# Loading the K projection weight through fp32 staging buffers on the SP queue, with the cast to bf16 on ScalarE

A Trainium2 kernel in raw Bass for eight cores, reviewed for correctness before it was run.

## The reference

~~~python
import numpy as np
import jax
import jax.numpy as jnp
def _softmax(x, axis=-1):
    return jax.nn.softmax(x, axis=axis)
def _gelu(x):
    return jax.nn.gelu(x, approximate=True)
def _silu(x):
    return jax.nn.silu(x)
def _sigmoid(x):
    return jax.nn.sigmoid(x)
def _layernorm(x, axis=-1, eps=1e-5):
    m = jnp.mean(x, axis=axis, keepdims=True)
    v = jnp.var(x, axis=axis, keepdims=True)
    return (x - m) / jnp.sqrt(v + eps)
def _scatter_add(tgt, idx, src, axis=0):
    return tgt.at[idx].add(src)
def _segment_sum(src, seg, n):
    return jax.ops.segment_sum(src, seg, n)
kernel_name = 'mk_adaln_d1_jaxref_1024_ee6137'
def setup_inputs(seed: int = 0):
    np.random.seed(seed)
    _w = jnp.asarray
    def _L0_attn_setup():
        import math
        import jax, jax.numpy as jnp
        import numpy as np
        EMB = 1024
        HEADS = 16
        HEAD_DIM = EMB // HEADS
        def _srms_norm(x, eps=1e-12):
            dtype = x.dtype
            xf = x.astype(jnp.float32)
            scale = 1.0 / math.sqrt(x.shape[-1])
            n = jnp.linalg.norm(xf * scale, axis=-1, keepdims=True)
            return (xf / jnp.maximum(n, eps)).astype(dtype)
        key = jax.random.key(seed)
        ks = jax.random.split(key, 6)
        b, l = (4, 4096)
        x = jax.random.normal(ks[0], (b, l, EMB), dtype=jnp.float32)
        std = math.sqrt(2.0 / (EMB + EMB))
        Wq = jax.random.normal(ks[1], (EMB, EMB), dtype=jnp.float32) * std
        Wk = jax.random.normal(ks[2], (EMB, EMB), dtype=jnp.float32) * std
        Wv = jax.random.normal(ks[3], (EMB, EMB), dtype=jnp.float32) * std
        Wu = jax.random.normal(ks[4], (EMB, EMB), dtype=jnp.float32) * std
        Wo = jax.random.normal(ks[5], (EMB, EMB), dtype=jnp.float32) * std
        return {'x': x, 'Wq': Wq, 'Wk': Wk, 'Wv': Wv, 'Wu': Wu, 'Wo': Wo}
    _L0_attn_in = _L0_attn_setup()
    def _L0_ffn_setup():
        import jax, jax.numpy as jnp
        import numpy as np
        QMAX = 127.0
        EPS = 1e-08
        def _quantize_per_token(x):
            amax = jnp.clip(jnp.max(jnp.abs(x), axis=-1, keepdims=True), EPS, None)
            scale = amax / QMAX
            x_q = jnp.clip(jnp.round(x / scale), -128, 127)
            return (x_q, scale)
        def _quantize_per_channel(w):
            amax = jnp.clip(jnp.max(jnp.abs(w), axis=-1, keepdims=True), EPS, None)
            scale = amax / QMAX
            w_q = jnp.clip(jnp.round(w / scale), -128, 127)
            return (w_q, scale)
        key = jax.random.key(seed)
        k1, k2, k3 = jax.random.split(key, 3)
        B, S, DIN, DOUT = (8, 4096, 1024, 1024)
        x = jax.random.normal(k1, (B, S, DIN), dtype=jnp.float32)
        weight = jax.random.normal(k2, (DOUT, DIN), dtype=jnp.float32) * 0.02
        bias = jax.random.normal(k3, (DOUT,), dtype=jnp.float32)
        return {'x': x, 'weight': weight, 'bias': bias}
    _L0_ffn_in = _L0_ffn_setup()
    _L0_c = _w((lambda *s: np.random.randn(*s).astype(np.float32) * 0.05)(8, 1024))
    _L0_wmod = _w((lambda *s: np.random.randn(*s).astype(np.float32) * 0.05)(1024, 6 * 1024) * (1024 ** -0.5))
    _d = {
        "L0_attn_x": _L0_attn_in["x"],
        "L0_attn_Wq": _L0_attn_in["Wq"],
        "L0_attn_Wk": _L0_attn_in["Wk"],
        "L0_attn_Wv": _L0_attn_in["Wv"],
        "L0_attn_Wu": _L0_attn_in["Wu"],
        "L0_attn_Wo": _L0_attn_in["Wo"],
        "L0_ffn_weight": _L0_ffn_in["weight"],
        "L0_ffn_bias": _L0_ffn_in["bias"],
        "L0_c": _L0_c,
        "L0_wmod": _L0_wmod,
    }
    _x0 = _d["L0_attn_x"]
    _d["L0_attn_x"] = jax.random.normal(jax.random.fold_in(jax.random.key(seed), 1), (8, 2048, 1024), dtype=_x0.dtype)
    del _x0
    return _d
def reference(L0_attn_x, L0_attn_Wq, L0_attn_Wk, L0_attn_Wv, L0_attn_Wu, L0_attn_Wo, L0_ffn_weight, L0_ffn_bias, L0_c, L0_wmod):
    def _L0_attn_ref(x, Wq, Wk, Wv, Wu, Wo):
        import math
        import jax, jax.numpy as jnp
        import numpy as np
        EMB = 1024
        HEADS = 16
        HEAD_DIM = EMB // HEADS
        def _srms_norm(x, eps=1e-12):
            dtype = x.dtype
            xf = x.astype(jnp.float32)
            scale = 1.0 / math.sqrt(x.shape[-1])
            n = jnp.linalg.norm(xf * scale, axis=-1, keepdims=True)
            return (xf / jnp.maximum(n, eps)).astype(dtype)
        b, l, d = x.shape
        h, hd = (HEADS, HEAD_DIM)
        scale = math.sqrt(hd)
        def proj(W):
            return jnp.einsum('bld,ed->ble', x, W).reshape(b, l, h, hd).transpose(0, 2, 1, 3)
        q = jax.nn.relu(proj(Wq)) / scale
        k = jax.nn.relu(proj(Wk)) / scale
        v = proj(Wv)
        u = jax.nn.silu(proj(Wu))
        kv = jnp.einsum('bhlk,bhlv->bhkv', k, v)
        out = jnp.einsum('bhlk,bhkv->bhlv', q, kv)
        out = _srms_norm(out) * u
        out = out.transpose(0, 2, 1, 3).reshape(b, l, d)
        return jnp.einsum('bld,ed->ble', out, Wo)
    def _L0_ffn_ref(x, weight, bias):
        import jax, jax.numpy as jnp
        import numpy as np
        QMAX = 127.0
        EPS = 1e-08
        def _quantize_per_token(x):
            amax = jnp.clip(jnp.max(jnp.abs(x), axis=-1, keepdims=True), EPS, None)
            scale = amax / QMAX
            x_q = jnp.clip(jnp.round(x / scale), -128, 127)
            return (x_q, scale)
        def _quantize_per_channel(w):
            amax = jnp.clip(jnp.max(jnp.abs(w), axis=-1, keepdims=True), EPS, None)
            scale = amax / QMAX
            w_q = jnp.clip(jnp.round(w / scale), -128, 127)
            return (w_q, scale)
        B, S, DIN = x.shape
        w_q, w_scale = _quantize_per_channel(weight.astype(jnp.float32))
        x_flat = x.reshape(-1, DIN).astype(jnp.float32)
        x_q, x_scale = _quantize_per_token(x_flat)
        out = jnp.matmul(x_q, w_q.T) * x_scale * w_scale.T
        out = out.reshape(B, S, -1) + bias
        return out.astype(x.dtype)
    x = L0_attn_x
    mod = (_silu(L0_c) @ L0_wmod).reshape(L0_c.shape[0], 6, 1, -1)
    sa, ca, ga, sb, cb, gb = (mod[:, 0], mod[:, 1], mod[:, 2], mod[:, 3], mod[:, 4], mod[:, 5])
    ga = (2 * (ga >= 0) - 1) * jnp.maximum(jnp.abs(ga), 0.25)
    gb = (2 * (gb >= 0) - 1) * jnp.maximum(jnp.abs(gb), 0.25)
    h = _layernorm(x, axis=-1) * (1 + ca) + sa
    x = x + ga * _L0_attn_ref(h, L0_attn_Wq, L0_attn_Wk, L0_attn_Wv, L0_attn_Wu, L0_attn_Wo)
    h = _layernorm(x, axis=-1) * (1 + cb) + sb
    x = x + gb * _L0_ffn_ref(h, L0_ffn_weight, L0_ffn_bias)
    return x
~~~

## The kernel before

This version passed the check below.

~~~python
import math
import numpy as np
import concourse.bass as bass
import concourse.mybir as mybir
from concourse.bass_utils import run_bass_kernel_spmd
F32 = mybir.dt.float32
BF16 = mybir.dt.bfloat16
F16 = mybir.dt.float16
AF = mybir.ActivationFunctionType
ALU = mybir.AluOpType
AX = mybir.AxisListType.X
D = 1024
T = 2048
NT = 4
NG = 16
NC = 8
HALF = 1536.0
UP = 1024.0
XR = 5
SR = 3
class Queue:
    def __init__(self, nc, name):
        self.sem = nc.alloc_semaphore("s_" + name)
        self.items = []
        self.n = 0
    def do(self, fn, *after, inc=True):
        self.items.append(([t for t in after if t is not None], fn, self.sem if inc else None, 1))
        if inc:
            self.n += 1
        return (self.sem, self.n)
    def dma(self, slot, out, in_, *after, add=False):
        slot.n += 16
        how = {"accum_op": ALU.add} if add else {}
        self.items.append(([t for t in after if t is not None],
                           lambda e: e.dma_start(out=out, in_=in_, **how), slot.sem, 16))
        return (slot.sem, slot.n)
    def emit(self, eng):
        seen = {}
        for after, fn, sem, step in self.items:
            need = {}
            for s, v in after:
                if v > need.get(s.name, (s, 0))[1]:
                    need[s.name] = (s, v)
            for s, v in need.values():
                if v > seen.get(s.name, 0):
                    eng.wait_ge(s, v)
                    seen[s.name] = v
            if fn is None:
                continue
            ins = fn(eng)
            if sem is not None:
                ins.then_inc(sem, step)
class Slot:
    def __init__(self, nc, name):
        self.sem = nc.alloc_semaphore("d_" + name)
        self.n = 0
def build_nc():
    nc = bass.Bass("TRN2", target_bir_lowering=False,
                   detect_race_conditions=False)
    def dram(name, shape, dt=F32, kind="ExternalInput"):
        return nc.dram_tensor(name, shape, dt, kind=kind)
    d_x = dram("x_tm", [T, D])
    d_w = {w: dram(w, [128, 2, NC, 512]) for w in ("wv", "wq", "wu")}
    d_w["wk"] = dram("wk", [128, NC, D])
    d_wo = dram("wo", [128, NC, D])
    d_fw = dram("ffn_w", [128, NC, D])
    d_fb = dram("ffn_b", [128, NC])
    d_cr = dram("c_row", [1, D])
    d_wa = dram("wmod_a", [128, NC, 2 * D])
    d_wb = dram("wmod_b", [128, 4, NC, D])
    d_rows = dram("rows", [6, D], kind="Internal")
    d_idb = dram("ident_bf", [128, 128], BF16)
    d_idh = dram("ident_h", [128, 128], F16)
    d_blk = dram("blocks_bf", [128, 128], BF16)
    d_out = dram("out_tm", [T, D], kind="ExternalOutput")
    BASE, CAP = 17440, 229368
    size = {F32: 4, BF16: 2, F16: 2}
    cur = [BASE]
    def sb(name, shape, dt=F32, at=None):
        nbytes = int(np.prod(shape[1:])) * size[dt]
        off = cur[0] if at is None else at
        if at is None:
            cur[0] = off + ((nbytes + 31) // 32) * 32
        assert off + nbytes <= CAP, f"SBUF overflow: {name} {off + nbytes - CAP}"
        return nc.alloc_sbuf_tensor_at(name, list(shape), dt, offset=off)
    h1_at = cur[0]
    h1 = sb("h1", [128, NT, NC, 512], BF16)
    wk_at = cur[0]
    wk = sb("wk_s", [128, NC, D], BF16)
    wv_at = cur[0]
    wv = sb("wv_s", [128, 2, NC, 512], BF16)
    wq_at = cur[0]
    wq = sb("wq_s", [128, 2, NC, 512], BF16)
    wu = sb("wu_s", [128, 2, NC, 512], BF16)
    wo = sb("wo_s", [128, NC, D], BF16)
    stage_at = cur[0]
    stage = [sb(f"stage{j}", [128, 2048]) for j in range(SR)]
    silr = sb("silr", [128, D])
    row_g = sb("row_g", [128, D])
    row_cb = sb("row_cb", [128, D])
    row_sb = sb("row_sb", [128, D])
    row_gbb = sb("row_gbb", [128, D])
    xr = [sb(f"xr{j}", [128, D]) for j in range(XR)]
    tmp_at = cur[0]
    xh = [sb(f"xh{j}", [128, D], BF16) for j in range(4)]
    kT = [sb(f"kT{j}", [128, D], BF16) for j in range(4)]
    vT = [sb(f"vT{j}", [128, D], BF16) for j in range(4)]
    tmp_end = cur[0]
    wa = [sb(f"wa{j}", [128, 2048], at=wq_at + 8192 * j) for j in range(NC)]
    xe = {g: sb(f"xe{g}", [128, D], at=h1_at + 16384 + 4096 * (g - 5)) for g in (5, 6, 7)}
    kT1 = [sb(f"kT1{j}", [128, D], BF16, at=h1_at + 24576 + 2048 * j) for j in range(4)]
    c_row = sb("c_row", [1, D], at=tmp_at)
    id_b = sb("id_b", [128, 128], BF16)
    id_h = sb("id_h", [128, 128], F16)
    blk = sb("blk", [128, 128], BF16)
    bias_c = sb("bias_c", [128, NC])
    on_f = sb("on_f", [1, 128])
    mod_c = [sb(f"mod_c{v}", [128, NC]) for v in range(4)]
    id_f = sb("id_f", [128, 128])
    ws_t = sb("ws_t", [NC, 128])
    warm = sb("warm", [128, 1])
    sgn_c = sb("sgn_c", [128, NC])
    abs_c = sb("abs_c", [128, NC])
    gbb_c = sb("gbb_c", [128, NC])
    sa_c = sb("sa_c", [128, NC])
    ca_c = sb("ca_c", [128, NC])
    ca1 = sb("ca1", [128, NC])
    ws_c = sb("ws_c", [128, NC])
    wm_c = sb("wm_c", [128, NC])
    wr_c = sb("wr_c", [128, NC])
    cst = sb("cst", [128, 4])
    halfc, nhalf, mhalf, upc = (cst[:, j:j + 1] for j in range(4))
    bn6 = [sb(f"bn6_{j}", [128, 12]) for j in range(4)]
    mv = [sb(f"mv{j}", [128, 2]) for j in range(4)]
    rt = [sb(f"rt{j}", [128, 1]) for j in range(4)]
    nmr = [sb(f"nmr{j}", [128, 1]) for j in range(4)]
    b6 = [sb(f"b6_{j}", [128, 12]) for j in range(2)]
    m2 = [sb(f"m2_{j}", [128, 2]) for j in range(2)]
    s2 = [sb(f"s2_{j}", [128, 2]) for j in range(2)]
    sq = [sb(f"sq_{j}", [128, 1]) for j in range(2)]
    nm = [sb(f"nm_{j}", [128, 1]) for j in range(2)]
    ve = [sb(f"ve{j}", [128, 1]) for j in range(2)]
    r2 = [sb(f"r2_{j}", [128, 1]) for j in range(2)]
    am = [sb(f"am{j}", [128, 1]) for j in range(2)]
    xs = [sb(f"xs{j}", [128, 1]) for j in range(4)]
    rs = [sb(f"rs{j}", [128, 1]) for j in range(2)]
    kv_bd = sb("kv_bd", [128, NC, 128], BF16)
    fq = sb("fq", [128, NC, D], BF16, at=wk_at)
    q_s = sb("q_s", [128, NC, 512], BF16, at=wv_at)
    u_s = [sb("u_s0", [128, NC, 512], BF16, at=wv_at + 8192),
           sb("u_s1", [128, NC, 512], BF16, at=tmp_at + 8192)]
    wi = [sb(f"wi{j}", [128, D], F16, at=tmp_at + 2048 * j) for j in range(8)]
    xq = [sb(f"xq{j}", [128, D], F16, at=stage_at + 16384 + 2048 * j) for j in range(2)]
    xqT = [sb(f"xqT{j}", [128, NC, 128], BF16, at=stage_at + 20480 + 2048 * j) for j in range(2)]
    osq = [sb(f"osq{j}", [128, 512], BF16, at=tmp_at + 16384 + 1024 * j) for j in range(2)]
    rn = [sb(f"rn{j}", [128, 512], F32, at=tmp_at + 18432 + 2048 * j) for j in range(2)]
    scr = sb("scr", [128, D], BF16, at=tmp_at + 22528)
    assert tmp_at + 24576 <= tmp_end
    h2 = [sb(f"h2_{j}", [128, D], F32, at=stage_at + 4096 * j) for j in range(4)]
    pb = [nc.alloc_psum_tensor(f"pb{i}", [128, 512], F32) for i in range(8)]
    def bank16(i, dt=BF16):
        return pb[i][:].bitcast(dt)
    PE, DVE, ACT, POOL, SP = (Queue(nc, n) for n in ("pe", "dve", "act", "pool", "sp"))
    sl_x = {POOL: [Slot(nc, f"x{j}") for j in range(XR)],
            SP: [Slot(nc, f"xb{j}") for j in range(XR)]}
    sl_f = [Slot(nc, f"fill{j}") for j in range(NT)]
    sl_o = [Slot(nc, f"o{j}") for j in range(XR)]
    sl_y = [Slot(nc, f"y{j}") for j in range(4)]
    sl_z = [Slot(nc, f"z{j}") for j in range(3)]
    sl_s = [Slot(nc, f"st{j}") for j in range(SR)]
    sl_a = [Slot(nc, f"a{j}") for j in range(2 * NC)]
    sl_w = {(w, hf): Slot(nc, f"{w}{hf}") for w in ("wv", "wq", "wu") for hf in range(2)}
    sl_e = {g: Slot(nc, f"xe{g}") for g in (5, 6, 7)}
    sl_k8 = [Slot(nc, f"wk{dc}") for dc in range(NC)]
    sl_c = Slot(nc, "const")
    sl_r = Slot(nc, "crow")
    sl_p = [Slot(nc, f"put{k}") for k in range(6)]
    sl_g = [Slot(nc, f"get{k}") for k in range(6)]
    x_tok = {}
    x_free = {}
    def xbuf(g):
        return xe[g] if g in xe else xr[g % XR]
    def x_prev(g):
        return g - 2 * XR if g - XR in xe else g - XR
    def load_x(q, key, g, after):
        s = key % XR
        if key in xe:
            x_tok[key] = q.dma(sl_e[key], xe[key][:], bass.AP(d_x, g * 128 * D, [[D, 128], [1, D]]), *after)
            return
        x_tok[key] = q.dma(sl_x[q][s], xr[s][:],
                           bass.AP(d_x, g * 128 * D, [[D, 128], [1, D]]), *after)
    w_tok = {}
    def load_wk(dc):
        w_tok["wk", dc] = POOL.dma(sl_k8[dc], wk[:, dc], bass.AP(d_w["wk"], dc * D, [[NC * D, 128], [1, D]]))
    def load_w(w, dst, hf, *after):
        w_tok[w, hf] = POOL.dma(sl_w[w, hf], dst[:, hf],
                                bass.AP(d_w[w], hf * NC * 512,
                                        [[2 * NC * 512, 128], [512, NC], [1, 512]]), *after)
    st_tok = {}
    st_free = {}
    wa_free = {}
    stream = ([(d_wb, (v * NC + 2 * c) * D, 4 * NC * D) for v in range(3) for c in range(4)]
              + [(d_wo, 2 * c * D, NC * D) for c in range(4)]
              + [(d_wb, (3 * NC + 2 * c) * D, 4 * NC * D) for c in range(4)]
              + [(d_fw, 2 * c * D, NC * D) for c in range(4)])
    AT = {"ga": 0, "sb": 4, "cb": 8, "wo": 12, "gb": 16, "ffn": 20}
    def load_stage(n, *after):
        if n < len(stream):
            src, off, row = stream[n]
            st_tok[n] = SP.dma(sl_s[n % SR], stage[n % SR][:], bass.AP(src, off, [[row, 128], [1, 2048]]),
                               st_free.get(n - SR), wa_free[NC - 1], *after)
    def staged(n, t):
        st_free[n] = t
        load_stage(n + SR)
    t_cr = SP.dma(sl_r, c_row[:], d_cr.ap())
    wa_tok = {}
    first = {0: (0, 1), 1: (2, 3), 2: (4, 5), 3: (6,), 4: (7,)}
    for dc in range(NC):
        for g in first.get(dc, ()):
            load_x(SP, g, g, ())
        for k in range(2):
            wa_tok[dc, k] = SP.dma(sl_a[2 * dc + k], wa[dc][:, D * k:D * k + D],
                                   bass.AP(d_wa, (2 * dc + k) * D, [[NC * 2 * D, 128], [1, D]]))
        if dc == 0:
            SP.dma(sl_c, id_b[:], d_idb.ap())
            SP.dma(sl_c, id_h[:], d_idh.ap())
            SP.dma(sl_c, blk[:], d_blk.ap())
            t_const = SP.dma(sl_c, bias_c[:], d_fb.ap())
    t_ones = DVE.do(lambda e: e.memset(on_f[:], 1.0))
    t_half = DVE.do(lambda e: e.memset(halfc, HALF))
    t_half = DVE.do(lambda e: e.memset(nhalf, -HALF))
    t_up = DVE.do(lambda e: e.memset(upc, math.log(UP)))
    t_mh = DVE.do(lambda e: e.memset(mhalf, -0.5))
    t_kvz = DVE.do(lambda e: e.memset(kv_bd[:], 0.0))
    for hf in range(2):
        t = PE.do(lambda e, hf=hf: e.matmul(pb[4 + hf][:], on_f[0:1, :], c_row[:, 512 * hf:512 * hf + 512],
                                            start=True, stop=True), t_cr, t_ones)
        t_silr = ACT.do(lambda e, hf=hf: e.activation(out=silr[:, 512 * hf:512 * hf + 512], in_=pb[4 + hf][:],
                                                      func=AF.Silu), t)
    xh_tok = {}
    tp_tok = {}
    ev_tok = {}
    mod_tok = {}
    nm_tok = {}
    def stats(g):
        j = g % 4
        x = xbuf(g)
        for hf in range(2):
            t = DVE.do(lambda e, hf=hf: e.bn_stats(
                out=bn6[j][:, 6 * hf:6 * hf + 6], in_=x[:, 512 * hf:512 * hf + 512]), x_tok[g])
        t = DVE.do(lambda e: e.bn_aggr(out=mv[j][:], in_=bn6[j][:]), t, nm_tok.get(g - 4))
        t = POOL.do(lambda e: e.tensor_scalar(out=rt[j][:], in0=mv[j][:, 1:2], scalar1=1e-5, scalar2=None,
                                              op0=ALU.add), t, xh_tok.get(g - 4))
        t = POOL.do(lambda e: e.tensor_tensor(out=rt[j][:], in0=rt[j][:], in1=mhalf, op=ALU.pow), t, t_mh)
        nm_tok[g] = POOL.do(lambda e: e.tensor_scalar(
            out=nmr[j][:], in0=mv[j][:, 0:1], scalar1=rt[j][:, 0:1], scalar2=-1.0,
            op0=ALU.mult, op1=ALU.mult), t)
    def xhat(g):
        i, j = divmod(g, 4)
        x = xbuf(g)
        xh_tok[g] = x_free[g] = ACT.do(lambda e: e.activation(
            out=xh[j][:], in_=x[:], func=AF.Identity, scale=rt[j][:, 0:1], bias=nmr[j][:, 0:1]),
            nm_tok[g], tp_tok.get((i - 1, 3)), t_silr if g < 2 else None)
    def transp(i, c):
        bank = bank16(2 + c % 2)
        for d in range(2):
            dc = 2 * c + d
            for j in range(4):
                tp = PE.do(lambda e, d=d, dc=dc, j=j: e.transpose(
                    out=bank[:, 512 * d + 128 * j:512 * d + 128 * j + 128],
                    in_=xh[j][:, 128 * dc:128 * dc + 128], identity=id_b[:]),
                    xh_tok[4 * i + j], t_const,
                    ev_tok.get((i, 2 * c - 3)) if c >= 2 else ev_tok.get((i - 1, 2 * c + 5)),
                    inc=(d == 1 and j == 3))
        tp_tok[i, c] = tp
        if i == 0:
            t = ACT.do(lambda e: e.copy(
                out=h1[:, i, 2 * c:2 * c + 2],
                in_=bank.rearrange("p (c o) -> p c o", c=2)), tp)
            ev_tok[i, 2 * c] = ev_tok[i, 2 * c + 1] = t
            return
        for d in range(2):
            dc = 2 * c + d
            if i == 1 and c == 3:
                ev_tok[i, dc] = DVE.do(lambda e, d=d, dc=dc: e.tensor_scalar(
                    out=h1[:, i, dc], in0=bank[:, 512 * d:512 * d + 512], scalar1=ca1[:, dc:dc + 1],
                    scalar2=sa_c[:, dc:dc + 1], op0=ALU.mult, op1=ALU.add), tp, mod_tok[dc])
                continue
            ev_tok[i, dc] = ACT.do(lambda e, d=d, dc=dc: e.activation(
                out=h1[:, i, dc], in_=bank[:, 512 * d:512 * d + 512], func=AF.Identity,
                scale=ca1[:, dc:dc + 1], bias=sa_c[:, dc:dc + 1]), tp, mod_tok[dc],
                kv_tok.get((1, 3)) if i == 3 else None)
    ring = {"banks": [4, 5, 6], "n": 0, "free": {}}
    def take():
        b = ring["banks"][ring["n"] % len(ring["banks"])]
        ring["n"] += 1
        return b, ring["free"].get(b)
    def mm8(lhs, rhs, bank, *after, each=None):
        for dc in range(NC):
            t = PE.do(lambda e, dc=dc: e.matmul(pb[bank][:], lhs(dc), rhs(dc),
                                                start=(dc == 0), stop=(dc == NC - 1)),
                      *after, each(dc) if each else None, inc=(dc == NC - 1))
        return t
    b7 = [None]
    k_tok, v_tok, kv_tok = {}, {}, {}
    kp_tok, vp_tok = {}, {}
    def kbuf(i, j):
        return kT1[j] if i == 1 else kT[j]
    def kproj(i, hf, j):
        b, free = take()
        t = kp_tok[i] = mm8(lambda dc: h1[:, i, dc, 128 * j:128 * j + 128], lambda dc: wk[:, dc, 512 * hf:512 * hf + 512],
                            b, free, w_tok["wk", NC - 1], each=lambda dc: ev_tok[i, dc])
        k_tok[i, j] = ring["free"][b] = ACT.do(lambda e: e.activation(
            out=kbuf(i, j)[:, 512 * hf:512 * hf + 512], in_=pb[b][:], func=AF.Relu, scale=0.125),
            t, kv_tok.get((0 if i == 2 else i - 1, j)) if i != 1 else None)
    k_free, k_last = {}, {}
    k_six = list(zip((4, 5, 6, 0, 1, 7), [(hf, j) for hf in range(2) for j in range(4)]))
    def k_step(dc):
        for b, (hf, j) in k_six:
            k_last[b] = PE.do(lambda e, b=b, hf=hf, j=j: e.matmul(
                pb[b][:], h1[:, 0, dc, 128 * j:128 * j + 128], wk[:, dc, 512 * hf:512 * hf + 512],
                start=(dc == 0), stop=(dc == NC - 1)),
                ev_tok[0, dc], w_tok["wk", dc], t_silr, inc=(dc == NC - 1))
        if dc < NC - 1:
            return
        for b, (hf, j) in k_six:
            k_tok[0, j] = k_free[b] = ACT.do(lambda e, b=b, hf=hf, j=j: e.activation(
                out=kT[j][:, 512 * hf:512 * hf + 512], in_=pb[b][:], func=AF.Relu, scale=0.125), k_last[b])
        for b in ring["banks"]:
            ring["free"][b] = k_free[b]
        b7[0] = k_free[7]
    def vproj(i, hf, j):
        b, free = take()
        t = vp_tok[i] = mm8(lambda dc: h1[:, i, dc, 128 * j:128 * j + 128], lambda dc: wv[:, hf, dc],
                            b, free, w_tok["wv", hf])
        v_tok[i, j] = ring["free"][b] = ACT.do(lambda e: e.copy(
            out=vT[j][:, 512 * hf:512 * hf + 512], in_=pb[b][:]), t, kv_tok.get((i - 1, j)))
    def kvprod(i, j):
        for p in range(NC):
            t = PE.do(lambda e, p=p: e.matmul(
                pb[p // 4][:, 128 * (p % 4):128 * (p % 4) + 128],
                kbuf(i, j)[:, 128 * p:128 * p + 128], vT[j][:, 128 * p:128 * p + 128],
                start=(i == 0 and j == 0 and p % 4 == 0),
                stop=(i == NT - 1 and j == 3 and p % 4 == 3)),
                k_tok[i, j], v_tok[i, j], k_free[0], k_free[1], inc=(p == NC - 1))
        kv_tok[i, j] = t
    row_tok, col_tok = {}, {}
    fold_tok = [None]
    put_tok = {}
    def mod_piece(v, c):
        n = AT[("ga", "sb", "cb", "gb")[v]] + c
        s = stage[n % SR]
        for d in range(2):
            col_tok[v] = DVE.do(lambda e, d=d: e.scalar_tensor_tensor(
                out=s[:, D * d:D * d + D], in0=s[:, D * d:D * d + D], scalar=1.0, in1=silr[:],
                op0=ALU.mult, op1=ALU.mult, accum_out=mod_c[v][:, 2 * c + d:2 * c + d + 1]),
                st_tok[n], t_silr)
        staged(n, col_tok[v])
    def put(k, col, *after):
        put_tok[k] = POOL.dma(sl_p[k], bass.AP(d_rows, k * D, [[NC, 128], [1, NC]]), col[:], *after)
    def get(k, row, *after):
        row_tok[k] = POOL.dma(sl_g[k], row[:], bass.AP(d_rows, k * D, [[0, 128], [1, D]]),
                              put_tok[k], *after)
    def mod_fin(v):
        m = mod_c[v]
        t = col_tok[v]
        if v == 2:
            t = DVE.do(lambda e: e.tensor_scalar_add(out=m[:], in0=m[:], scalar1=1.0), t)
        elif v != 1:
            t1 = DVE.do(lambda e: e.tensor_scalar(out=sgn_c[:], in0=m[:], scalar1=0.0, scalar2=2.0,
                                                  op0=ALU.is_ge, op1=ALU.mult), t)
            t = DVE.do(lambda e: e.scalar_tensor_tensor(out=abs_c[:], in0=sgn_c[:], scalar=1.0, in1=m[:],
                                                        op0=ALU.subtract, op1=ALU.mult), t1)
            t = DVE.do(lambda e: e.tensor_scalar_max(out=abs_c[:], in0=abs_c[:], scalar1=0.25), t)
            t = DVE.do(lambda e: e.scalar_tensor_tensor(out=m[:], in0=sgn_c[:], scalar=1.0, in1=abs_c[:],
                                                        op0=ALU.subtract, op1=ALU.mult), t)
        if v == 3:
            t = DVE.do(lambda e: e.tensor_tensor(out=gbb_c[:], in0=m[:], in1=bias_c[:], op=ALU.mult),
                       t, t_const)
        col_tok[v] = t
    def row(v, dst, *after):
        put(v, mod_c[v], col_tok[v])
        get(v, dst, *after)
    def wo_piece(c):
        n = AT["wo"] + c
        s = stage[n % SR]
        for d in range(2):
            t = DVE.do(lambda e, d=d: e.tensor_tensor(
                out=wo[:, 2 * c + d], in0=s[:, 1024 * d:1024 * d + 1024], in1=row_g[:], op=ALU.mult),
                st_tok[n], row_tok[0])
        fold_tok[0] = t
        staged(n, t)
    fw_tok, wi_free, fq_tok = {}, {}, {}
    def ffn_quant(ec):
        c, d = divmod(ec, 2)
        n = AT["ffn"] + c
        w = stage[n % SR][:, 1024 * d:1024 * d + 1024]
        t = DVE.do(lambda e: e.tensor_reduce(
            out=wm_c[:, ec:ec + 1], in_=w, axis=AX, op=ALU.max, apply_absolute_value=True), st_tok[n])
        t = DVE.do(lambda e: e.tensor_scalar(
            out=ws_c[:, ec:ec + 1], in0=wm_c[:, ec:ec + 1], scalar1=1e-8, scalar2=1.0 / 127.0,
            op0=ALU.max, op1=ALU.mult), t)
        t = DVE.do(lambda e: e.reciprocal(out=wr_c[:, ec:ec + 1], in_=ws_c[:, ec:ec + 1]), t)
        fw_tok[ec] = DVE.do(lambda e: e.tensor_scalar(
            out=wi[ec][:], in0=w, scalar1=wr_c[:, ec:ec + 1], scalar2=HALF,
            op0=ALU.mult, op1=ALU.add), t, tp_tok[NT - 1, 3],
            kv_tok[NT - 1, 3] if ec > 3 else None)
        if d:
            staged(n, fw_tok[ec])
    def ffn_transp(ec):
        bank = bank16(7, F16)
        for ic in range(NC):
            tp = PE.do(lambda e, ic=ic: e.transpose(
                out=bank[:, 128 * ic:128 * ic + 128], in_=wi[ec][:, 128 * ic:128 * ic + 128],
                identity=id_h[:]), fw_tok[ec], b7[0], t_const, inc=(ic == NC - 1))
        wi_free[ec] = tp
        b7[0] = fq_tok[ec] = ACT.do(lambda e: e.activation(
            out=fq[:, :, 128 * ec:128 * ec + 128],
            in_=bank.rearrange("p (c o) -> p c o", c=NC), func=AF.Identity, bias=nhalf),
            tp, t_half, kp_tok[NT - 1])
    def wa_sum(dc):
        for col, k in ((ca_c, 0), (sa_c, 1)):
            t = DVE.do(lambda e, col=col, k=k: e.scalar_tensor_tensor(
                out=wa[dc][:, D * k:D * k + D], in0=wa[dc][:, D * k:D * k + D], scalar=1.0, in1=silr[:],
                op0=ALU.mult, op1=ALU.mult, accum_out=col[:, dc:dc + 1]), wa_tok[dc, k], t_silr)
        wa_free[dc] = t
        mod_tok[dc] = DVE.do(lambda e: e.tensor_scalar_add(
            out=ca1[:, dc:dc + 1], in0=ca_c[:, dc:dc + 1], scalar1=1.0), t)
    def scale(dc):
        ev_tok[0, dc] = DVE.do(lambda e: e.tensor_scalar(
            out=h1[:, 0, dc], in0=h1[:, 0, dc], scalar1=ca1[:, dc:dc + 1], scalar2=sa_c[:, dc:dc + 1],
            op0=ALU.mult, op1=ALU.add), ev_tok[0, dc], mod_tok[dc])
    eight = [(hf, j) for hf in range(2) for j in range(4)]
    scaled = 0
    for dc in range(NC):
        for g in first.get(dc, ()):
            stats(g)
            xhat(g)
            load_wk(g)
        if dc == 1:
            for c in range(4):
                transp(0, c)
        wa_sum(dc)
        while 0 < dc >= scaled:
            scale(scaled)
            k_step(scaled)
            scaled += 1
        if dc > 3:
            transp(1, dc - 4)
    t_idf = DVE.do(lambda e: e.tensor_copy(out=id_f[:], in_=id_b[:]), t_const)
    def more_x(g):
        load_x(POOL, g, g, (x_free[x_prev(g)],))
    load_w("wv", wv, 0, wa_tok[6, 1])
    for g in (8, 9):
        more_x(g)
    load_w("wv", wv, 1)
    for g in (10, 11, 12):
        more_x(g)
    for n in range(SR):
        load_stage(n, w_tok["wv", 0])
    def piece(v, c):
        mod_piece(v, c)
        if c == 3:
            mod_fin(v)
    mods = [lambda v=v, c=c: piece(v, c) for v in range(4) for c in range(4)]
    mods[12:12] = [lambda c=c: wo_piece(c) for c in range(4)]
    def mod():
        if mods:
            mods.pop(0)()
    for hf, j in eight[6:]:
        kproj(0, hf, j)
    for n, (hf, j) in enumerate(eight):
        kproj(1, hf, j)
        if n > 3:
            stats(4 + n)
    for n, (hf, j) in enumerate(eight):
        vproj(0, hf, j)
        if 1 < n < 6:
            xhat(6 + n)
            if n < 5:
                more_x(11 + n)
        mod()
        if n >= 5:
            kvprod(0, n - 5)
    for n, (hf, j) in enumerate(eight):
        vproj(1, hf, j)
        if n == 0:
            kvprod(0, 3)
        if n >= 5:
            kvprod(1, n - 5)
        if n < 4:
            transp(2, n)
            stats(12 + n)
        if n == 3:
            row(0, row_g)
        mod()
    load_w("wq", wq, 0, wa_free[NC - 1])
    row(1, row_sb)
    load_w("wq", wq, 1)
    row(2, row_cb)
    for h in range(2):
        load_w("wu", wu, h)
    for n, (hf, j) in enumerate(eight):
        kproj(2, hf, j)
        if n == 0:
            kvprod(1, 3)
        if n < 4:
            mod()
        else:
            xhat(8 + n)
    row(3, row_g, fold_tok[0])
    put(4, gbb_c, col_tok[3])
    get(4, row_gbb)
    for n, (hf, j) in enumerate(eight):
        vproj(2, hf, j)
        if n >= 5:
            kvprod(2, n - 5)
        if 1 < n < 6:
            transp(3, n - 2)
    for n, (hf, j) in enumerate(eight):
        kproj(3, hf, j)
        if n == 0:
            kvprod(2, 3)
    for n, (hf, j) in enumerate(eight):
        vproj(3, hf, j)
        if n >= 5:
            kvprod(3, n - 5)
    def load_ln():
        ACT.do(lambda e: e.activation(out=warm[:], in_=halfc, func=AF.Ln), t_half)
    load_ln()
    u_tok, q_tok, ou_tok, o_tok = {}, {}, {}, {}
    w_done, f_done = {}, {}
    o_free, s_free = {}, {}
    osq_tok, ln_tok, rn_tok, ot_tok, s_tok = {}, {}, {}, {}, {}
    t_kv = [None]
    x_t, u_bank = {}, {}
    def qproj(i, ec):
        b, free = take()
        t = mm8(lambda dc: wq[:, ec // 4, dc, 128 * (ec % 4):128 * (ec % 4) + 128],
                lambda dc: h1[:, i, dc], b, free, w_tok["wq", ec // 4])
        if i == 0 and ec > 1:
            q_tok[i, ec] = ring["free"][b] = DVE.do(lambda e: e.tensor_scalar(
                out=q_s[:, ec], in0=pb[b][:], scalar1=0.0, scalar2=0.125, op0=ALU.max, op1=ALU.mult),
                t, vp_tok[NT - 1])
            return
        q_tok[i, ec] = ring["free"][b] = ACT.do(lambda e: e.activation(
            out=q_s[:, ec], in_=pb[b][:], func=AF.Relu, scale=0.125), t, vp_tok[NT - 1],
            ou_tok.get((i - 1, ec)))
    def uproj(i, ec):
        b, free = take()
        t = mm8(lambda dc: wu[:, ec // 4, dc, 128 * (ec % 4):128 * (ec % 4) + 128],
                lambda dc: h1[:, i, dc], b, free, w_tok["wu", ec // 4])
        u_bank[i, ec] = b, t
    def usilu(i, ec):
        b, t = u_bank[i, ec]
        u_tok[i, ec] = ring["free"][b] = ACT.do(lambda e: e.activation(
            out=u_s[i % 2][:, ec], in_=pb[b][:], func=AF.Silu), t, vp_tok[NT - 1], kv_tok[NT - 1, 3],
            w_done.get(4 * (i - 2) + 3), wi_free[NC - 1] if i else None)
        ou_tok[i, ec] = DVE.do(lambda e: e.tensor_tensor(
            out=u_s[i % 2][:, ec], in0=q_s[:, ec], in1=u_s[i % 2][:, ec], op=ALU.mult),
            ot_tok[8 * i + ec], u_tok[i, ec])
    def ohead(i, p):
        b = p % 2
        n = 8 * i + p
        o_tok[i, p] = PE.do(lambda e: e.matmul(pb[b][:], kv_bd[:, p], q_s[:, p], start=True, stop=True),
                            q_tok[i, p], t_kv[0], o_free.get(b))
        osq_tok[n] = ACT.do(lambda e: e.activation(out=osq[n % 2][:], in_=pb[b][:], func=AF.Square,
                                                   scale=UP),
                            o_tok[i, p], s_tok.get(n - 2), kv_tok[NT - 1, 3])
    def shead(i, p):
        b = p % 2
        n = 8 * i + p
        s_tok[n] = PE.do(lambda e: e.matmul(pb[2][:], blk[:], osq[n % 2][:], start=True, stop=True),
                         osq_tok[n], ln_tok.get(n - 1), t_const, ev_tok[NT - 1, 7])
        ln_tok[n] = t = ACT.do(lambda e: e.activation(
            out=rn[n % 2][:], in_=pb[2][:], func=AF.Ln, scale=1.0 / 64.0),
            s_tok[n], ot_tok.get(n - 2))
        rn_tok[n] = ACT.do(lambda e: e.activation(
            out=rn[n % 2][:], in_=rn[n % 2][:], func=AF.Exp, scale=-0.5, bias=upc), t, t_up)
        ot_tok[n] = o_free[b] = DVE.do(lambda e: e.scalar_tensor_tensor(
            out=q_s[:, p], in0=rn[n % 2][:], scalar=1e12, in1=pb[b][:],
            op0=ALU.min, op1=ALU.mult), rn_tok[n], o_tok[i, p])
    def last_head(i):
        shead(i, 7)
        usilu(i, 0)
    def xunit(i, n):
        if n < 8:
            qproj(i, n)
            if n > 1:
                shead(i, n - 2)
            if n:
                ohead(i, n - 1)
        else:
            uproj(i, n - 8)
            if n == 8:
                shead(i, 6)
                ohead(i, 7)
                if i == 0:
                    last_head(0)
            else:
                usilu(i, n - 8)
    xq_tok, xqT_tok, y_tok, t_tok = {}, {}, {}, {}
    h_tok, hb_tok, r_tok, am_tok, x_p, sq_tok = {}, {}, {}, {}, {}, {}
    acts = {}
    def wproj(g, hf, act=False):
        i, j = divmod(g, 4)
        x = xr[(NG + g) % XR]
        a = g % 2
        acts[g] = act
        b, free = take()
        t = mm8(lambda dc: u_s[i % 2][:, dc, 128 * j:128 * j + 128],
                lambda dc: wo[:, dc, 512 * hf:512 * hf + 512], b, free, ou_tok[i, 7], fold_tok[0])
        w_done[g] = t
        sl = slice(512 * hf, 512 * hf + 512)
        if act:
            x_t[g, hf] = ring["free"][b] = DVE.do(lambda e: e.scalar_tensor_tensor(
                out=x[:, sl], in0=pb[b][:], scalar=1.0, in1=x[:, sl], op0=ALU.mult, op1=ALU.add,
                accum_out=s2[a][:, hf:hf + 1]), t, x_tok[NG + g])
        else:
            x_t[g, hf] = ring["free"][b] = DVE.do(lambda e: e.tensor_tensor(
                out=x[:, sl], in0=pb[b][:], in1=x[:, sl], op=ALU.add), t, x_tok[NG + g])
    def norm1(g):
        x = xr[(NG + g) % XR]
        a = g % 2
        if acts[g]:
            t = DVE.do(lambda e: e.tensor_scalar(
                out=nm[a][:], in0=s2[a][:, 0:1], scalar1=s2[a][:, 1:2], scalar2=-1.0 / D,
                op0=ALU.add, op1=ALU.mult), x_t[g, 0], x_t[g, 1])
            sq_tok[g] = ACT.do(lambda e: e.activation(
                out=scr[:], in_=x[:], func=AF.Square, bias=nm[a][:, 0:1], accum_out=sq[a][:]),
                t, kv_tok[NT - 1, 3])
            tv, var, k = sq_tok[g], sq[a], 1.0 / D
            mean, op = nm[a], ALU.add
        else:
            for hf in range(2):
                t = DVE.do(lambda e, hf=hf: e.bn_stats(out=b6[a][:, 6 * hf:6 * hf + 6],
                                                      in_=x[:, 512 * hf:512 * hf + 512]), x_t[g, hf])
            t = DVE.do(lambda e: e.bn_aggr(out=m2[a][:], in_=b6[a][:]), t)
            tv, var, k = t, m2[a][:, 1:2], 1.0
            mean, op = m2[a], ALU.subtract
        tv = POOL.do(lambda e: e.tensor_scalar(out=ve[a][:], in0=var[:, 0:1], scalar1=k, scalar2=1e-5,
                                               op0=ALU.mult, op1=ALU.add), tv)
        r_tok[g] = POOL.do(lambda e: e.tensor_tensor(out=r2[a][:], in0=ve[a][:], in1=mhalf,
                                                     op=ALU.pow), tv, t_mh, hb_tok.get(g - 2))
        h_tok[g] = DVE.do(lambda e: e.scalar_tensor_tensor(
            out=h2[g % 4][:], in0=x[:], scalar=mean[:, 0:1], in1=row_cb[:], op0=op, op1=ALU.mult),
            row_tok[2], y_out.get(g - 4), t, fw_tok[7])
    def norm2(g):
        a = g % 2
        h = h2[g % 4]
        t = hb_tok[g] = DVE.do(lambda e: e.scalar_tensor_tensor(
            out=h[:], in0=h[:], scalar=r2[a][:, 0:1], in1=row_sb[:],
            op0=ALU.mult, op1=ALU.add), h_tok[g], r_tok[g], row_tok[1])
        t = DVE.do(lambda e: e.tensor_reduce(out=am[a][:], in_=h[:], axis=AX, op=ALU.max,
                                             apply_absolute_value=True), t)
        t = DVE.do(lambda e: e.tensor_scalar(out=xs[g % 4][:], in0=am[a][:], scalar1=1e-8,
                                             scalar2=1.0 / 127.0, op0=ALU.max, op1=ALU.mult),
                   t, y_tok.get(g - 4))
        am_tok[g] = DVE.do(lambda e: e.reciprocal(out=rs[a][:], in_=xs[g % 4][:]),
                           t, xq_tok.get(g - 2))
    def quant(g):
        a = g % 2
        n = 2 if g == NG - 1 else 1
        for k in range(n):
            sl = slice(D // n * k, D // n * (k + 1))
            xq_tok[g] = xq_tok[g, k] = ACT.do(lambda e, sl=sl: e.activation(
                out=xq[a][:, sl], in_=h2[g % 4][:, sl], func=AF.Identity, scale=rs[a][:, 0:1], bias=halfc),
                am_tok[g], t_half, t_tok.get(g - 2), fw_tok[NC - 1])
    def tquant(g):
        a = g % 2
        n = 2 if g == NG - 1 else 1
        banks = [bank16(7, F16), bank16(0, F16)]
        free = [b7[0], o_free[0]]
        m = NC // n
        t_part = {}
        for ic in range(NC):
            t_part[ic // m] = PE.do(lambda e, ic=ic: e.transpose(
                out=banks[ic // m][:, 128 * ic:128 * ic + 128], in_=xq[a][:, 128 * ic:128 * ic + 128],
                identity=id_h[:]), xq_tok[g, ic // m], free[ic // m], inc=(ic % m == m - 1))
        t_tok[g] = t_part[n - 1]
        for k in range(n):
            t = ACT.do(lambda e, k=k: e.activation(
                out=xqT[a][:, m * k:m * k + m],
                in_=banks[k][:, D // n * k:D // n * (k + 1)].rearrange("p (c o) -> p c o", c=m),
                func=AF.Identity, bias=nhalf), t_part[k], f_done.get(g - 2), fw_tok[NC - 1])
            for ic in range(m * k, m * k + m):
                xqT_tok[g, ic] = t
        b7[0] = t
    def fproj(g, hf):
        key = NG + g
        x = xr[key % XR]
        a = g % 2
        for c0, c1 in ((512, 768), (768, 1024)) if (g, hf) == (NG - 1, 1) else ((512 * hf, 512 * hf + 512),):
            b, free = take()
            sl = slice(c0, c1)
            ps = pb[b][:, 0:c1 - c0]
            for ic in range(NC):
                t = PE.do(lambda e, ic=ic, sl=sl, ps=ps: e.matmul(
                    ps, xqT[a][:, ic], fq[:, ic, sl], start=(ic == 0), stop=(ic == NC - 1)),
                    free, xqT_tok[g, ic], fq_tok[7], inc=(ic == NC - 1))
            f_done[g] = t
            y_tok[g] = ring["free"][b] = DVE.do(lambda e, sl=sl, ps=ps: e.scalar_tensor_tensor(
                out=h2[g % 4][:, sl], in0=ps, scalar=xs[g % 4][:, 0:1], in1=row_g[:, sl],
                op0=ALU.mult, op1=ALU.mult), t, row_tok["gws"])
            if g == NG - 1:
                t = DVE.do(lambda e, sl=sl: e.tensor_tensor(out=x[:, sl], in0=x[:, sl], in1=h2[g % 4][:, sl],
                                                            op=ALU.add), y_tok[g], xg_tok[0])
                y_out[g, c0] = SP.dma(sl_z[c0 // 256 - hf], bass.AP(d_out, g * 128 * D + c0, [[D, 128], [1, c1 - c0]]),
                                      x[:, sl], t, fill_tok[g // 4])
            elif hf:
                y_out[g] = POOL.dma(sl_y[g % 4], out_rows(g), h2[g % 4][:], y_tok[g], x_out[g], add=True)
    y_out, x_out, fill_tok = {}, {}, {}
    xg_tok = [None]
    def out_rows(g):
        return bass.AP(d_out, g * 128 * D, [[D, 128], [1, D]])
    def fill():
        for i in range(NT):
            fill_tok[i] = SP.dma(sl_f[i], bass.AP(d_out, i * 512 * D, [[D, 128], [128 * D, 4], [1, D]]),
                                 bass.AP(row_gbb, 0, [[D, 128], [0, 4], [1, D]]), row_tok[4])
    def residual(g):
        key = NG + g
        if g == NG - 1:
            xg_tok[0] = DVE.do(lambda e: e.tensor_tensor(
                out=xr[key % XR][:], in0=xr[key % XR][:], in1=row_gbb[:], op=ALU.add),
                h_tok[g], sq_tok[g], row_tok[4])
            return
        x_out[g] = POOL.dma(sl_o[key % XR], out_rows(g), xr[key % XR][:], x_t[g, 0], x_t[g, 1],
                            fill_tok[g // 4], add=True)
        if g + XR < NG:
            load_x(SP, key + XR, g + XR, (x_out[g], h_tok[g], sq_tok.get(g)))
    kvprod(NT - 1, 3)
    for b in range(2):
        for s in range(2):
            src = bass.AP(pb[b], 64 * s * 512 + 64 * s, [[512, 64], [128, 4], [1, 64]])
            t_kv[0] = ACT.do(lambda e, b=b, s=s, src=src: e.copy(
                out=kv_bd[64 * s:64 * s + 64, 4 * b:4 * b + 4, 64 * s:64 * s + 64], in_=src),
                kv_tok[NT - 1, 3], t_kvz)
    o_free[0] = o_free[1] = t_kv[0]
    ring["banks"] = [4, 5, 6, 3]
    ring["n"] = 0
    ring["free"][3] = ev_tok[NT - 1, 7]
    for g in range(XR):
        load_x(SP, NG + g, g, (x_free.get(NG + g - XR),))
    def last_row():
        t = PE.do(lambda e: e.matmul(pb[7][0:NC, 0:128], ws_c[:], id_f[:], start=True, stop=True),
                  fw_tok[NC - 1], t_idf, b7[0])
        b7[0] = t = DVE.do(lambda e: e.tensor_copy(out=ws_t[:], in_=pb[7][0:NC, 0:128]), t)
        put_tok[5] = POOL.dma(sl_p[5], bass.AP(d_rows, 5 * D, [[128, NC], [1, 128]]), ws_t[:], t)
        get(5, silr, col_tok[3])
    def gws():
        row_tok["gws"] = DVE.do(lambda e: e.tensor_tensor(out=row_g[:], in0=row_g[:], in1=silr[:],
                                                          op=ALU.mult), row_tok[3], row_tok[5])
    for n in range(16):
        xunit(0, n)
        if 5 < n < 14:
            ffn_quant(n - 6)
        if n > 8:
            ffn_transp(n - 9)
    load_ln()
    fill()
    for g in range(NG):
        i, j = divmod(g, 4)
        act = j >= 2 or i == NT - 1
        if i + 1 < NT:
            xunit(i + 1, 4 * j)
            if g:
                quant(g - 1)
            else:
                ffn_transp(NC - 1)
            wproj(g, 0, act)
            if j == 2:
                last_head(i + 1)
            xunit(i + 1, 4 * j + 1)
            wproj(g, 1, act)
            norm1(g)
            if g == 0:
                last_row()
            xunit(i + 1, 4 * j + 2)
            if g:
                tquant(g - 1)
            if g > 1:
                fproj(g - 2, 0)
            norm2(g)
            xunit(i + 1, 4 * j + 3)
            if j == 3 and i + 2 < NT:
                load_ln()
            if g > 1:
                fproj(g - 2, 1)
            residual(g)
            if g == 1:
                gws()
            continue
        if j == 0:
            quant(g - 1)
        wproj(g, 0, act)
        wproj(g, 1, act)
        norm1(g)
        fproj(g - 2, 0)
        norm2(g)
        tquant(g - 1)
        fproj(g - 2, 1)
        quant(g)
        residual(g)
    for hf in range(2):
        fproj(NG - 2, hf)
    tquant(NG - 1)
    for hf in range(2):
        fproj(NG - 1, hf)
    SP.do(None, *y_out.values(), inc=False)
    with nc.Block() as block:
        @block.sync
        def _(eng):
            SP.emit(eng)
        @block.gpsimd
        def _(eng):
            POOL.emit(eng)
        @block.vector
        def _(eng):
            DVE.emit(eng)
        @block.scalar
        def _(eng):
            ACT.emit(eng)
        @block.tensor
        def _(eng):
            PE.emit(eng)
    return nc
def _layout(w):
    return np.ascontiguousarray(w.T.reshape(8, 128, 2, 512).transpose(1, 2, 0, 3))
def kernel(L0_attn_x, L0_attn_Wq, L0_attn_Wk, L0_attn_Wv, L0_attn_Wu,
           L0_attn_Wo, L0_ffn_weight, L0_ffn_bias, L0_c, L0_wmod):
    import ml_dtypes
    bf = ml_dtypes.bfloat16
    x = np.ascontiguousarray(np.asarray(L0_attn_x, dtype=np.float32))
    wmod = np.asarray(L0_wmod, np.float32).reshape(8, 128, 6, 1024)
    shared = {
        "wq": _layout(np.asarray(L0_attn_Wq, np.float32)),
        "wk": np.ascontiguousarray(
            np.asarray(L0_attn_Wk, np.float32).T.reshape(8, 128, 1024).transpose(1, 0, 2)),
        "wv": _layout(np.asarray(L0_attn_Wv, np.float32)),
        "wu": _layout(np.asarray(L0_attn_Wu, np.float32)),
        "wo": np.ascontiguousarray(
            np.asarray(L0_attn_Wo, np.float32).T.reshape(8, 128, 1024).transpose(1, 0, 2)),
        "ffn_w": np.ascontiguousarray(
            np.asarray(L0_ffn_weight, np.float32).reshape(8, 128, 1024).transpose(1, 0, 2)),
        "ffn_b": np.ascontiguousarray(np.asarray(L0_ffn_bias, np.float32).reshape(128, 8)),
        "wmod_a": np.ascontiguousarray(
            wmod.reshape(1024, 6, 8, 128)[:, [1, 0]].transpose(3, 2, 1, 0)).reshape(128, 8, 2048),
        "wmod_b": np.ascontiguousarray(
            wmod.reshape(1024, 6, 128, 8)[:, 2:].transpose(2, 1, 3, 0)),
        "ident_bf": np.eye(128).astype(bf),
        "ident_h": np.eye(128).astype(np.float16),
        "blocks_bf": np.kron(np.eye(2), np.ones((64, 64))).astype(bf),
    }
    carr = np.asarray(L0_c, np.float32)
    in_maps = []
    for b in range(8):
        m = dict(shared)
        m["x_tm"] = np.ascontiguousarray(x[b])
        m["c_row"] = np.ascontiguousarray(carr[b:b + 1])
        in_maps.append(m)
    nc = build_nc()
    res = run_bass_kernel_spmd(nc, in_maps, core_ids=list(range(8)))
    return np.stack([np.asarray(res.results[b]["out_tm"]) for b in range(8)])
~~~

## The change

The K weight used to arrive by casting DMAs issued from the GpSimd queue. Each of its eight 1024-column slices now travels as a plain fp32 DMA on the SP queue, interleaved with the `wa` modulation slices, and ScalarE copies it into the bf16 `wk` tile. The fp32 slices borrow SBUF whose usual tenants arrive later: the four `row_*` tiles and the first part of the `stage` area. An extra wait on the last cast holds back the first stage loads, and the first row broadcast is given the same token.

~~~diff
--- before.py
+++ after.py
@@ -95,8 +95,9 @@
     wo = sb("wo_s", [128, NC, D], BF16)
     stage_at = cur[0]
     stage = [sb(f"stage{j}", [128, 2048]) for j in range(SR)]
     silr = sb("silr", [128, D])
+    rows_at = cur[0]
     row_g = sb("row_g", [128, D])
     row_cb = sb("row_cb", [128, D])
     row_sb = sb("row_sb", [128, D])
     row_gbb = sb("row_gbb", [128, D])
@@ -106,8 +107,10 @@
     kT = [sb(f"kT{j}", [128, D], BF16) for j in range(4)]
     vT = [sb(f"vT{j}", [128, D], BF16) for j in range(4)]
     tmp_end = cur[0]
     wa = [sb(f"wa{j}", [128, 2048], at=wq_at + 8192 * j) for j in range(NC)]
+    wkf = [sb(f"wkf{dc}", [128, D], at=(rows_at if dc < 4 else stage_at - 16384) + 4096 * dc)
+           for dc in range(NC)]
     xe = {g: sb(f"xe{g}", [128, D], at=h1_at + 16384 + 4096 * (g - 5)) for g in (5, 6, 7)}
     kT1 = [sb(f"kT1{j}", [128, D], BF16, at=h1_at + 24576 + 2048 * j) for j in range(4)]
     c_row = sb("c_row", [1, D], at=tmp_at)
     id_b = sb("id_b", [128, 128], BF16)
@@ -190,9 +193,12 @@
         x_tok[key] = q.dma(sl_x[q][s], xr[s][:],
                            bass.AP(d_x, g * 128 * D, [[D, 128], [1, D]]), *after)
     w_tok = {}
     def load_wk(dc):
-        w_tok["wk", dc] = POOL.dma(sl_k8[dc], wk[:, dc], bass.AP(d_w["wk"], dc * D, [[NC * D, 128], [1, D]]))
+        wkf_tok[dc] = SP.dma(sl_k8[dc], wkf[dc][:], bass.AP(d_w["wk"], dc * D, [[NC * D, 128], [1, D]]))
+    def cast_wk(dc):
+        w_tok["wk", dc] = ACT.do(lambda e: e.copy(out=wk[:, dc], in_=wkf[dc][:]), wkf_tok[dc])
+    wkf_tok = {}
     def load_w(w, dst, hf, *after):
         w_tok[w, hf] = POOL.dma(sl_w[w, hf], dst[:, hf],
                                 bass.AP(d_w[w], hf * NC * 512,
                                         [[2 * NC * 512, 128], [512, NC], [1, 512]]), *after)
@@ -214,11 +220,14 @@
         load_stage(n + SR)
     t_cr = SP.dma(sl_r, c_row[:], d_cr.ap())
     wa_tok = {}
     first = {0: (0, 1), 1: (2, 3), 2: (4, 5), 3: (6,), 4: (7,)}
+    before = {1: (0, 1), 2: (2, 3), 3: (4,), 4: (5,), 5: (6,), 6: (7,)}
     for dc in range(NC):
         for g in first.get(dc, ()):
             load_x(SP, g, g, ())
+        for c in before.get(dc, ()):
+            load_wk(c)
         for k in range(2):
             wa_tok[dc, k] = SP.dma(sl_a[2 * dc + k], wa[dc][:, D * k:D * k + D],
                                    bass.AP(d_wa, (2 * dc + k) * D, [[NC * 2 * D, 128], [1, D]]))
         if dc == 0:
@@ -435,12 +444,13 @@
     for dc in range(NC):
         for g in first.get(dc, ()):
             stats(g)
             xhat(g)
-            load_wk(g)
         if dc == 1:
             for c in range(4):
                 transp(0, c)
+        for c in before.get(dc, ()):
+            cast_wk(c)
         wa_sum(dc)
         while 0 < dc >= scaled:
             scale(scaled)
             k_step(scaled)
@@ -456,9 +466,9 @@
     load_w("wv", wv, 1)
     for g in (10, 11, 12):
         more_x(g)
     for n in range(SR):
-        load_stage(n, w_tok["wv", 0])
+        load_stage(n, w_tok["wv", 0], w_tok["wk", NC - 1])
     def piece(v, c):
         mod_piece(v, c)
         if c == 3:
             mod_fin(v)
@@ -491,9 +501,9 @@
         if n < 4:
             transp(2, n)
             stats(12 + n)
         if n == 3:
-            row(0, row_g)
+            row(0, row_g, w_tok["wk", NC - 1])
         mod()
     load_w("wq", wq, 0, wa_free[NC - 1])
     row(1, row_sb)
     load_w("wq", wq, 1)
~~~

## The check

The check is the build for the chip, then a run in the instruction-level simulator with its race detector on. The run must end, and the outputs must be finite and agree with the reference within bounds. The ways it can end:

A. it passes
B. a data race: two accesses to the same memory (SBUF, PSUM or DRAM) that nothing orders, a PSUM bank conflict among them
C. a semaphore race: a wait that different increments can meet, or an increment or clear that is not ordered with a wait and can change what the wait sees
D. deadlock or hang: instructions wait on each other for ever, whether the build finds the cycle, the simulator stops, or the run times out
E. NaN or inf turns up in an output or on the way
F. wrong values: finite, but they differ from the reference by more than the check allows
G. a read of memory that was never written or still holds another tile's data, or an access out of bounds
H. the build refuses the kernel: no space, an operand or instruction that the hardware rules do not allow, or a check of the builder such as low-precision accumulation
I. the chip stops the program with an error

## The review, before the run

**Addresses of the new buffers.** `wkf[0..3]` start at `rows_at` and cover `row_g`, `row_cb`, `row_sb` and `row_gbb`, 4096 bytes each. For `dc >= 4` the address is `stage_at - 16384 + 4096 * dc`. So `wkf[4..7]` fill `stage_at` to `stage_at + 16384`, which is `stage[0]` and `stage[1]`.

**Other tenants of that range.** `wa[j]` sits at `wq_at + 8192 * j` for j = 0..7.
- `wq`, `wu` and `wo` take 16384 bytes each, so `stage_at = wq_at + 49152 = wq_at + 8192 * 6`.
- `wa[6]` is therefore exactly `stage[0]`, and `wa[7]` is exactly `stage[1]`. The existing `wa_free[NC - 1]` wait in `load_stage` exists for this overlap.
- `wkf[4]` and `wkf[5]` are the two halves of `wa[6]`. `wkf[6]` and `wkf[7]` are the two halves of `wa[7]`.

**What orders these tenants.** SP issues, in program order:
- dc=3: `wkf[4]`
- dc=4: `wkf[5]`
- dc=5: `wkf[6]`
- dc=6: `wkf[7]`, then both halves of `wa[6]`
- dc=7: both halves of `wa[7]`

The `wa` loads read `wa_tok[dc, k] = SP.dma(sl_a[2 * dc + k], wa[dc][:, D * k:D * k + D], ...)` with no `after`. `load_wk` has none either, and neither do the `load_x(SP, g, g, ())` calls between them. SP reaches its first wait only at `load_stage`.

Two conflicts follow:
- Write against write: the DMA into `wkf[4]` and the DMA into `wa[6][:, 0:1024]` target the same bytes on different semaphores. The Trainium skill's "DMA: Bandwidth & Descriptors" says a shared queue does not order the writes of two DMAs.
- Write against read: `cast_wk(4)` on ACT waits only for `wkf_tok[4]`. Nothing makes the `wa[6]` DMA wait for that cast. The pairs 5/`wa[6]`, 6/`wa[7]` and 7/`wa[7]` are the same.

The tightest pair is `wkf[7]`. Its cast follows the evacuations of `transp(1, 1)` in ACT order, which need PE to get past `k_step(5)`. Only three DMAs stand between the `wkf[7]` load and the `wa[7]` half that overwrites it. At about 1.4 µs per 512 KiB, modulation weights could replace K weights before the cast. Even if the timing happens to favour the cast, the ordering is absent and a race detector should report it.

**The new guards.** `load_stage(n, w_tok["wv", 0], w_tok["wk", NC - 1])` protects the casts from later stage loads. It does nothing for `wa[6]` and `wa[7]`, which come earlier.

**Checked and safe:**
- Row tiles: before the first broadcast POOL already waits in `more_x(13)` for `xhat(8)`, which follows the last cast in ACT order, so the token in `row(0, row_g, w_tok["wk", NC - 1])` is covered and `emit` adds no wait for it. The later `get` calls follow on the same in-order queue, and ACT's counter at the last cast covers casts 0–6.
- `k_step(dc)` waits on `w_tok["wk", dc]`. The `before` map creates each token no later than its consumer: 0 and 1 at dc=1, 2 and 3 at dc=2, up to 7 at dc=6.
- `kproj` waits on the last cast, and `fq` over `wk` still waits on `kp_tok[NT - 1]`.
- Semaphores: each `sl_k8` slot carries one DMA of 16, and ACT counts by 1, so no wait is ambiguous.
- Deadlock: the casts wait only on DMAs that SP issues without waiting.
- Build: the SP transfers are fp32 to fp32, so HWDGE needs no cast. `wkf_tok` exists before its first call, and all offsets stay below `CAP`.
- Numerics: an ACT copy to bf16 stands in for the DMA cast, so precision is comparable.

**Least trusted place:** the `else stage_at - 16384` base of `wkf`, against the unguarded `wa[6]` and `wa[7]` loads.

Chances: A 4%, B 88%, C 1%, D 1%, E 0.5%, F 4%, G 0.5%, H 0.5%, I 0.5%.

Forecast: B

## The result

The version failed with a data race.

~~~text
RaceCondition: Single-core race (core 0)
WRITE(wa6_80) without proper synchronization with prior op WRITE(wkf4_86) that updates d_wk4 to 16, but this WRITE only waited on d_wk4 >= 0. Both are SDMA packets (numbered per (queue, engine) ring, over the whole run, in the order their producers registered them): prior is packets on HWDGE queue of SP (qSPDynamicHW) engines 0,1,2,3,4,5,6,7,8,9,10,11,12,13,14,15 (#22 on engine 0); current is packets on HWDGE queue of SP (qSPDynamicHW) engines 0,1,2,3,4,5,6,7,8,9,10,11,12,13,14,15 (#33 on engine 0): same ring (engine 0), but no packet from #22 up to (not including) #33 carries DMB or WB, and a [cut]
Prior Instruction I-209 :  SP DMACopy out=[dt.float32@wkf4_86_set:[[1024, 128], [1, 1024]]] in=[dt.float32@wk_set+4096:[[8192, 128], [1, 1024]]] queue=qSPDynamicHW mode=Copy oob_is_err=True cce_op=AluOpType.bypass single_packet=False ant_dge_precooked=True  update:S[d_wk4]+=16
Current Instruction I-220 :  SP DMACopy out=[dt.float32@wa6_80_set:[[2048, 128], [1, 1024]]] in=[dt.float32@wmod_a_set+12288:[[16384, 128], [1, 1024]]] queue=qSPDynamicHW mode=Copy oob_is_err=True cce_op=AluOpType.bypass single_packet=False ant_dge_precooked=True  update:S[d_a12]+=16
~~~

## The repair

A later version passed the same check. Against the failing version:

~~~diff
--- before.py
+++ after.py
@@ -105,13 +105,14 @@
     tmp_at = cur[0]
     xh = [sb(f"xh{j}", [128, D], BF16) for j in range(4)]
     kT = [sb(f"kT{j}", [128, D], BF16) for j in range(4)]
+    vT_at = cur[0]
     vT = [sb(f"vT{j}", [128, D], BF16) for j in range(4)]
     tmp_end = cur[0]
     wa = [sb(f"wa{j}", [128, 2048], at=wq_at + 8192 * j) for j in range(NC)]
-    wkf = [sb(f"wkf{dc}", [128, D], at=(rows_at if dc < 4 else stage_at - 16384) + 4096 * dc)
-           for dc in range(NC)]
     xe = {g: sb(f"xe{g}", [128, D], at=h1_at + 16384 + 4096 * (g - 5)) for g in (5, 6, 7)}
     kT1 = [sb(f"kT1{j}", [128, D], BF16, at=h1_at + 24576 + 2048 * j) for j in range(4)]
+    wkf_at = [rows_at + 4096 * j for j in range(4)] + [vT_at, vT_at + 4096, stage_at + 16384, h1_at + 28672]
+    wkf = [sb(f"wkf{dc}", [128, D], at=wkf_at[dc]) for dc in range(NC)]
     c_row = sb("c_row", [1, D], at=tmp_at)
     id_b = sb("id_b", [128, 128], BF16)
     id_h = sb("id_h", [128, 128], F16)
@@ -467,7 +468,7 @@
     for g in (10, 11, 12):
         more_x(g)
     for n in range(SR):
-        load_stage(n, w_tok["wv", 0], w_tok["wk", NC - 1])
+        load_stage(n, w_tok["wv", 0], w_tok["wk", 6])
     def piece(v, c):
         mod_piece(v, c)
         if c == 3:
~~~

## Which parts matter

Each of these was run through the same check:

- only the part of the repair at lines 108 to 108 (from `vT = [sb(f"vT{j}", [128, D], BF16) for j in range(4)]`) of the failing version: failed with a data race, as before
- only the part of the repair at lines 470 to 470 (from `load_stage(n, w_tok["wv", 0], w_tok["wk", NC - 1])`) of the failing version: failed with a data race, as before
- the repair without its part at lines 111 to 115 (from `wkf = [sb(f"wkf{dc}", [128, D], at=(rows_at if dc < 4 else stage_at - `) of the failing version: failed with a data race, as before
- the repair without its part at lines 470 to 470 (from `load_stage(n, w_tok["wv", 0], w_tok["wk", NC - 1])`) of the failing version: passed the check

## Why

The fault is the placement of `wkf[4..7]`, taken from `at=(rows_at if dc < 4 else stage_at - 16384) + 4096 * dc`. For `dc` 4 to 7 these four tiles fill `stage_at` to `stage_at + 16384`. The `wq`, `wu` and `wo` tiles take 16384 bytes each, so `stage_at = wq_at + 49152 = wq_at + 8192 * 6`. That is where `wa[6]` starts, and `wa[7]` follows it. `wkf[4]` and `wkf[5]` are therefore the two halves of `wa[6]`, and `wkf[6]` and `wkf[7]` are the two halves of `wa[7]`.

All of these loads sit on the SP queue, and none of them has an `after` token. The tool's pair can be counted out:
- `wkf[4]` is loaded at `dc` 3, because `before` holds `3: (4,)`. Its source offset is 4 * 1024, which matches `wk_set+4096`.
- Ten SP DMAs follow it: two halves of `wa[3]`, x tile 7, `wkf[5]`, two halves of `wa[4]`, `wkf[6]`, two halves of `wa[5]`, and `wkf[7]`.
- The eleventh is the first half of `wa[6]`, with source offset 12 * 1024 = 12288 and slot `d_a12`. The tool shows I-209 and I-220, and #22 and #33 on engine 0, which are also eleven apart.

SP has executed no wait by then, so the tool writes `this WRITE only waited on d_wk4 >= 0`. It also says that the shared ring does not help, because no packet between the two carries a barrier.

The new wait in `load_stage(n, w_tok["wv", 0], w_tok["wk", NC - 1])` comes too late. It guards the stage loads, which are issued after both `wa` tiles.

The repair moves the four tiles with `wkf_at`, away from every `wa` tile:
- `wkf[4]` and `wkf[5]` go over `vT`. ACT first writes `vT` in `vproj(0, ...)`, whose matmuls follow `kproj` in PE order, and `kproj` waits for the last cast.
- `wkf[6]` goes to `stage_at + 16384`. That is `stage[2]`, which begins where `wa[7]` ends, and its first load waits for the cast.
- `wkf[7]` goes to `h1_at + 28672`. That is past `xe[7]` and under `kT1[2]` and `kT1[3]`, whose writers also follow the `kproj` wait.

The runs of parts agree. Without lines 111 to 115 the race stays. Line 108 alone only names an address and changes nothing, although `wkf_at` needs that name. Line 470 alone does not help, and the repair without it passes. It merely loosens the stage wait from the cast of slice 7 to the cast of slice 6, which is the only one whose buffer still lies in `stage`.

The repair is a cure. The two writers no longer share bytes, so nothing needs ordering between them.

The message is cut, and it names one pair. By the addresses, `wkf[5]`, `wkf[6]` and `wkf[7]` have the same fault, and so has the read by each of casts 4 to 7 against the `wa` load. No run reports those pairs, and moving fewer than four tiles was not run.

## On a chip

It could do harm on a chip: modulation weights landing in `wkf[4..7]` before ScalarE reads them would become K weights, with no error raised. The Trainium skill's "DMA: Bandwidth & Descriptors" says that two DMAs on one queue are not ordered in their writes, and in the code nothing makes the `wa` loads wait for the casts. Whether the timing would expose it in a given run is not shown.

## The review in hindsight

The review was right, and its first conflict is the pair that the tool reports. The deciding step was to work out "`stage_at = wq_at + 49152 = wq_at + 8192 * 6`" and so see that the borrowed stage space still belonged to `wa[6]` and `wa[7]`. It then listed the SP loads in issue order and found that "SP reaches its first wait only at `load_stage`".

It also saw that the new stage guard "does nothing for `wa[6]` and `wa[7]`, which come earlier". The failing run bears this out, since that guard was in place and the race was still reported.

Its write-against-read conflicts, and the timing estimate for `wkf[7]`, were not tested by the run, whose message names one write against write. No step in it is contradicted by the runs.

## What to carry to other kernels

When a change borrows address space by a hand-written offset, compute the byte range and list every tile that lies there, those placed with `at=` included, not only the tile whose name appears in the offset. A guard on one tenant's loads does not protect the borrowed bytes from another tenant that is loaded earlier. Two DMAs issued from SP into the same bytes need a semaphore wait between them, because sharing a ring does not order their writes. Moving a buffer to other bytes can remove a conflict without adding a wait; check at the new place that earlier tenants are finished before the load, and that the next writer waits for the buffer's last reader.
